# A change to a kernel

A Trainium2 kernel in raw Bass. Each change is traced through the code before it is run; then its result is given, and at the end why.

## The inputs

From the reference program:

~~~python
kernel_name = 'mk_gnn_resnorm_d2_gnn_r8_07e23e'
~~~

The reference program's inputs, by name, type and shape:

~~~text
x: float32 [6250, 128]
src: int32 [100000]
dst: int32 [100000]
edge_attr_16: float32 [100000, 16]
L0_gnn_Wl: float32 [3, 128, 128]
L0_gnn_bl: float32 [3, 128]
L0_gnn_Wr: float32 [3, 128, 128]
L1_gnn_Wf: float32 [128, 272]
L1_gnn_bf: float32 [128]
L1_gnn_Ws: float32 [128, 272]
L1_gnn_bs: float32 [128]
L1_gnn_bn_gamma: float32 [128]
L1_gnn_bn_beta: float32 [128]
L1_gnn_ln_gamma: float32 [128]
L1_gnn_ln_beta: float32 [128]
~~~

## The kernel

This version passes the check below. Parts that the changes do not touch are left out, as marked.

~~~python
import concourse.bass as bass
from concourse import mybir
from concourse.alu_op_type import AluOpType as ALU
from contextlib import ExitStack
P = 128
N = 6250
E = 100000
F = 128
ED = 16
NW = -(-N // P)
NP = NW * P
NT = -(-E // P)
EP = NT * P
G = 4
UB = 16
GB = UB // G
NS = -(-(NT + NW - 1) // UB) * UB
NG = NS // G
NC = -(-NS // P)
CW = 7
NCH = NW // CW
FA = F + 1
PAD = 1 << 20
EPS = 1e-5
assert NW == CW * NCH and EP == P * NT
def build_gnn(nc, x, xT, src, dst, ea, eaT, w0, bl, blT, w1, we, b1, bn, out):
    f32, i32, bf16 = mybir.dt.float32, mybir.dt.int32, mybir.dt.bfloat16
    ACT = mybir.ActivationFunctionType
    X = mybir.AxisListType.X
    ctx = ExitStack()
    with ctx:
        def sb(name, shape, dt=f32):
            return ctx.enter_context(nc.sbuf_tensor(name, shape, dt))
        def sem(name):
            return ctx.enter_context(nc.semaphore(name))
        def dram(name, shape, dt=f32):
            return nc.dram_tensor(name, shape, dt).ap()
        def every_partition(row, n):
            return bass.AP(row.tensor, row.offset, [[0, P], [1, n]])
        y_dram = dram("y_dram", (NP, F))
        q_dram = dram("q_dram", (NP, 2 * F))
        dst_sorted = dram("dst_sorted", (NT, P), i32)
        src_sorted = dram("src_sorted", (NT, P), i32)
        eaT_sorted = dram("eaT_sorted", (ED, EP))
        regs_dram = dram("regs_dram", (3, NC * P), i32)
        fb_dst = dram("fb_dst", (EP, 1), i32)
        fb_src = dram("fb_src", (EP, 1), i32)
        fb_ea = dram("fb_ea", (EP, ED))
        x_sb = sb("x_sb", [P, NW * F])
        acc = sb("acc", [P, NW * FA])
        pq = sb("pq", [P, NW * 2 * F])
        r_off = NW * F
        res = pq[:, r_off:2 * r_off]
        dlo = sb("dlo", [P, NC * P])
        srcs = sb("srcs", [P, NC * P], i32)
        regs = sb("regs", [1, 3 * NC * P], i32)
        xT_sb = acc[:, 0:NW * F]
        zero = sb("zero", [P, 1])
        iota = sb("iota", [P, P])
        ident = sb("ident", [P, P])
        ones = sb("ones", [P, P])
        mask = sb("mask", [P, P])
        w0_sb = sb("w0_sb", [P, 3, 2 * F])
        w1_sb = sb("w1_sb", [P, 4 * F])
        we_sb = sb("we_sb", [ED, 2 * F])
        blT_sb = sb("blT_sb", [P, 3])
        bl2 = sb("bl2", [P, F])
        b1_sb = sb("b1_sb", [P, 2 * F])
        bn_sb = sb("bn_sb", [P, 4, F])
        inv = sb("inv", [P, NW])
        cnt = sb("cnt", [P, NW])
        gath = sb("gath", [P, UB, 2 * F])
        msg = gath[:, :, 0:FA]
        qg = gath[:, :, :].rearrange("p (g t) f -> p g t f", t=G)
        idx = sb("idx", [P, UB], i32)
# ... lines 76 to 78 left out
        Y_STAGE, Q_STAGE = 1792, 1792
        oh4 = work[:, 3584:4096].rearrange("p (u f) -> p u f", f=P)
        tmp = work[:, 3584:4480].rearrange("p (u f) -> p u f", f=F)
        tmp2 = work[:, 4480:5376].rearrange("p (u f) -> p u f", f=F)
        x1c = work[:, 5376:6272].rearrange("p (u f) -> p u f", f=F)
        oh = work[:, 0:2048].rearrange("p (g t f) -> p g t f", g=GB, t=G)
        ohT = work[:, 2048:3072].rearrange("p (g t f) -> p g t f", g=2, t=G)
        pre = work[:, 3072:5120].rearrange("p (g t f) -> p g t f", g=2, t=G)
        lg = work[:, 5120:7168].rearrange("p (g t f) -> p g t f", g=2, t=G)
        sg = work[:, 7168:7680].rearrange("p (t f) -> p t f", t=G)
        sp_ = work[:, 7680:8192].rearrange("p (t f) -> p t f", t=G)
        mm = work[:, 8192:9216].rearrange("p (g t f) -> p g t f", g=2, t=G)
        ea_sb = sb("ea_sb", [ED, UB, P])
        mean = sb("mean", [P, F])
        bscale = sb("bscale", [P, F])
        small = sb("small", [P, 4, F])
        st6 = sb("st6", [P, CW, 6])
        mv = sb("mv", [P, CW, 2])
        ve = sb("ve", [P, CW])
        rs = sb("rs", [P, CW])
        rt = sb("rt", [P, CW])
        nm = sb("nm", [P, CW])
# ... lines 101 to 107 left out
        def part(n, dt=f32):
            v = pq[:, at[0]:at[0] + n]
            at[0] += n
            return v if dt == f32 else v.bitcast(dt)
        d_nat = part(NT + 1, i32)
        d_f = part(NT + 1)
        junk = part(NT)
        d_win = work[:, 5376:5376 + NT // 2].bitcast(bf16)
        d_rows = part(NC * P, i32)
        s_rows = part(NC * P, i32)
        d_rowsf = part(NC * P)
        s_rowsf = part(NC * P)
        assert at[0] <= r_off
        NB = NW + 1
        sch = sb("sch", [P, 20, 52])
        schi = sb("schi", [P, 4, 52], i32)
        kcol = sb("kcol", [P, NC])
        tki = sb("tki", [P, NC], i32)
        tabf = sb("tabf", [P, 3, NC])
        tabi = sb("tabi", [P, 3, NC], i32)
        flag = sb("flag", [P, 1], i32)
        tri = sb("tri", [P, P])
        fd = sb("fd", [P, 1], i32)
# ... lines 131 to 138 left out
        ps = ctx.enter_context(nc.psum_tensor("ps", [P, 8, 512], f32))
        ps_prod = ps[:, 0:4, :].rearrange("p b (h f) -> p (b h) f", h=2)
        ps_tr = ps[:, 4:8, :].rearrange("p b (h f) -> p (b h) f", h=4)
        ps_pre = ps[:, 0:4, :].rearrange("p (g b) (h f) -> p g (b h) f", g=2, h=2)
        ps_ohT = ps[:, 4:6, :].rearrange("p g (t f) -> p g t f", t=G)
        ps_agg = ps[:, 6:8, :].rearrange("p g (t f) -> p g t f", t=G)
        names = """const loads dnat w0_in xT_first xT_rest y_written products dve cnt S
            tki tab tab_back idx_given idx_sorted ea_sorted rows rowsf rows_tr dlo_ready srcs_ready
            fl f_onehot f_rank f_pos f_scattered f_done
            idx_ready onehots tiles_added tiles_summed h_ready h_transposed h_copied
            prod_act prod_dve var_z rs_z coef_z x1_ready x1_tr x1_copied x1_prod p_done q_staged q_written x_kept acc_clear
            qi oh1 oh_tr oh_copied pre_ready added absd expd logd diffd sigd spd msgd agg
            agg_added bn_sum bn_sq sq_ready sq_used cen_ready bv_var bv_rs
            passed y_free q_free o_free f_free h_scaled var_a rs_a coef_a normed_a a_used var_b rs_b coef_b o_ready o_written ones_col"""
        s = {n: sem("s_" + n) for n in names.split()}
        s_msg = [sem(f"s_msg{u}") for u in range(UB)]
        s_qg = [sem(f"s_qg{g}") for g in range(GB)]
        s_ea = [sem(f"s_ea{g}") for g in range(GB)]
        LOADS = 8
        FROM_ONE = ("products", "prod_act", "prod_dve", "h_copied", "x1_copied", "x1_prod", "h_transposed", "x1_tr", "x_kept", "o_ready", "spd", "msgd", "diffd", "y_free", "o_free", "f_free")
        block = ctx.enter_context(nc.Block())
        def alone(engine):
            engine.sem_inc(s["passed"], 1)
        PAIRS = [(0, 1), (2, 3), (4, 5), (6,)]
        QUADS = [(0, 1, 2, 3), (4, 5, 6)]
        XT_PARTS = [(0, 2), (2, NCH)]
        P_BANKS = (0, 1, 6, 7)
        def y_staged(slot, w=0, n=CW):
            return work[:, bass.ds(slot * (CW * F) + (Y_STAGE + w * F), n * F)].rearrange("p (u f) -> p u f", f=F)
        def q_staged(slot, w=0, n=CW):
            return work[:, bass.ds(slot * (CW * 2 * F) + (Q_STAGE + w * 2 * F), n * 2 * F)]\
                .rearrange("p (u f) -> p u f", f=2 * F)
        def chunk(t, it, n):
            return t[:, bass.ds(it * (CW * n), CW * n)].rearrange("p (u f) -> p u f", f=n)
        @block.sync
        def _(sp):
# ... lines 175 to 182 left out
            for part_, (c0, c1) in zip(("xT_first", "xT_rest"), XT_PARTS):
                sp.dma_start(xT_sb[:, c0 * CW * P:c1 * CW * P], xT[:, c0 * CW * P:c1 * CW * P]).then_inc(s[part_], 16)
            d2 = dst[0:EP].rearrange("(t e) -> t e", e=P)
            s2 = src[0:EP].rearrange("(t e) -> t e", e=P)
            sp.dma_start(dst_sorted, d2).then_inc(s["idx_given"], 16)
            sp.dma_start(src_sorted, s2).then_inc(s["idx_given"], 16)
            with sp.Fori(0, NCH) as it:
                sp.wait_ge(s["prod_act"], (it + 1) * 2 + 1)
                sp.dma_start(y_dram[bass.ds(it * (CW * P), CW * P), :].rearrange("(u p) f -> p u f", p=P),
                             y_staged(it % 2)).then_inc(s["y_written"], 16)
                sp.wait_ge(s["y_written"], (it + 1) * 16)
                sp.sem_inc(s["y_free"], 1)
            sp.wait_ge(s["tki"], 1)
            unsorted = sp.value_load(flag[0:1, 0:1], min_val=0, max_val=P)
            with sp.If(unsorted > 0):
                with sp.Fori(0, NT) as t:
                    sp.wait_ge(s["f_free"], t + 1)
                    with nc.allow_non_contiguous_dma(reason="a column of indices"):
                        sp.dma_start(fd[:, :], dst[bass.ds(t * P, P)].rearrange("(e o) -> e o", o=1)).then_inc(s["fl"], 16)
# ... lines 202 to 207 left out
                with nc.allow_non_contiguous_dma(reason="edge attributes transposed"):
                    for h in range(2):
                        sp.dma_start(eaT_sorted[:, h * EP // 2:(h + 1) * EP // 2],
                                     fb_ea[h * EP // 2:(h + 1) * EP // 2, :].rearrange("e k -> k e"))\
                            .then_inc(s["ea_sorted"], 16)
            sp.wait_ge(s["tab"], 1)
            with nc.allow_non_contiguous_dma(reason="the schedule, transposed"):
# ... lines 215 to 218 left out
            with sp.If(unsorted < 1):
                sp.wait_ge(s["rows"], 2 * NC * 16)
                for h in range(2):
                    sp.dma_start(eaT_sorted[:, h * EP // 2:(h + 1) * EP // 2],
                                 eaT[:, h * EP // 2:(h + 1) * EP // 2]).then_inc(s["ea_sorted"], 16)
            with sp.Fori(0, 2) as layer:
                with sp.Fori(0, NCH) as it:
                    sp.wait_ge(s["prod_act"], ((layer + 1) * NCH + it + 1) * 2 + 1)
                    sp.wait_ge(s["prod_dve"], ((layer + 1) * NCH + it + 1) * 2 + 1)
                    sp.dma_start(y_dram[bass.ds(it * (CW * P), CW * P), :].rearrange("(u p) f -> p u f", p=P),
                                 y_staged(it % 2)).then_inc(s["y_written"], 16)
                    sp.wait_ge(s["y_written"], ((layer + 1) * NCH + it + 1) * 16)
                    sp.sem_inc(s["y_free"], 1)
            with sp.Fori(0, NCH) as it:
                sp.wait_ge(s["q_staged"], (it + 1) * 4 + 2)
                sp.dma_start(q_dram[bass.ds(it * (CW * P), CW * P), :].rearrange("(u p) f -> p u f", p=P),
                             q_staged(it % 2)).then_inc(s["q_written"], 16)
                sp.wait_ge(s["q_written"], (it + 1) * 16)
                sp.sem_inc(s["q_free"], 1)
            sp.wait_ge(s["ea_sorted"], 32)
            tile_regs = [sp.alloc_register(f"sp_tile{u}") for u in range(UB)]
            with sp.Fori(0, NG // GB) as m:
                sp.reg_load(tile_regs, regs[0:1, bass.ds(m * UB + 2 * NC * P, UB)])
                cols = [sp.snap(r, min_val=0, max_val=EP - P) for r in tile_regs]
                for g in range(GB):
                    sp.wait_ge(s["pre_ready"], m * GB + g + 1)
                    alone(sp)
                    for t in range(G):
                        sp.dma_start(ea_sb[:, g * G + t, :], eaT_sorted[:, bass.ds(cols[g * G + t], P)])\
                            .then_inc(s_ea[g], 16)
            full = N // P // CW * CW
            with sp.Fori(0, NCH - 1) as it:
                sp.wait_ge(s["o_ready"], it + 1 + 1)
                sp.dma_start(out[bass.ds(it * (CW * P), CW * P), :].rearrange("(u p) f -> p u f", p=P), hr)\
                    .then_inc(s["o_written"], 16)
                sp.wait_ge(s["o_written"], (it + 1) * 16)
                sp.sem_inc(s["o_free"], 1)
            sp.wait_ge(s["o_ready"], NCH + 1)
            last = (NCH - 1) * CW * P
            nfull = (N - last) // P
# ... lines 259 to 264 left out
        def _(pool):
# ... lines 266 to 271 left out
            gp.iota(iota[:, :], pattern=[[1, P]], base=0, channel_multiplier=0,
                    allow_small_or_imprecise_dtypes=True).then_inc(s["const"], 1)
            gp.iota(kcol[:, :], pattern=[[P, NC]], base=0, channel_multiplier=1,
                    allow_small_or_imprecise_dtypes=True).then_inc(s["const"], 1)
            pool.wait_ge(s["const"], 6)
            gp.affine_select(out=ident[:, :], in_=ident[:, :], compare_op=ALU.not_equal, fill=1.0, base=0,
# ... lines 278 to 293 left out
                    pool.sem_inc(s["f_free"], 1)
# ... lines 295 to 300 left out
            def sage_gathers(layer):
                pool.wait_ge(s["y_written"], (layer + 1) * (NCH * 16))
                alone(pool)
                with pool.Fori(0, NS // UB) as it:
                    for half in range(2):
                        pool.wait_ge(s["idx_ready"], layer * (2 * NS // UB) + it * 2 + half + 1)
                        alone(pool)
                        for u in range(half * UB // 2, (half + 1) * UB // 2):
                            pool.indirect_dma_start(
                                msg[:, u, 0:F], None, y_dram,
                                bass.IndirectOffsetOnAxis(ap=idx[:, u:u + 1], axis=0)).then_inc(s_msg[u], 16)
# ... lines 312 to 316 left out
                gp.tensor_copy(chunk(x_sb, it, F), x1c).then_inc(s["x_kept"], 1)
# ... lines 318 to 344 left out
        def _(pe):
# ... lines 346 to 377 left out
            def sage_sums(layer):
                with pe.Fori(0, NS // UB) as it:
                    for u in range(UB):
                        step = layer * NS + it * UB + u
                        pe.wait_ge(s_msg[u], layer * (NS // UB * 16) + (it + 1) * 16)
                        pe.wait_ge(s["onehots"], step + 1)
                        pe.wait_ge(s["tiles_added"], step + 1)
                        te.matmul(ps[:, u % 4, 0:FA], lhsT=oh4[:, u % 4, :], rhs=msg[:, u, :],
                                  start=True, stop=True).then_inc(s["tiles_summed"], 1)
            def sage_layer(layer):
                sage_sums(layer)
                pe.wait_ge(s["tiles_added"], (layer + 1) * NS + 4)
                alone(pe)
                with pe.Fori(0, NCH) as it:
                    c = layer * NCH + it
                    for k, wins in enumerate(QUADS):
                        pe.wait_ge(s["h_ready"], c * CW + wins[-1] + 1)
                        pe.wait_ge(s["h_copied"], c * 2 + 1)
                        for u in wins:
                            last = te.transpose(ps_tr[:, u, :], hr[:, u, :], ident[:, :])
                        last.then_inc(s["h_transposed"], 1)
                    for b, wins in enumerate(PAIRS):
                        pe.wait_ge(s["h_copied"], c * 2 + b // 2 + 1 + 1)
                        pe.wait_ge(s["prod_dve"] if b % 2 else s["prod_act"], (c + NCH) * 2 + 1)
                        for u in wins:
                            last = te.matmul(ps_prod[:, u, :], lhsT=hT[:, u, :],
                                             rhs=w0_sb[:, bass.ds(layer + 1, 1), :].rearrange("p a n -> p (a n)"),
                                             start=True, stop=True)
                        last.then_inc(s["products"], 1)
            with pe.Fori(0, 2) as layer:
                sage_layer(layer)
            sage_sums(2)
            pe.wait_ge(s["tiles_added"], 3 * NS + 4)
            with pe.Fori(0, NCH) as it:
                pe.wait_ge(s["x1_ready"], it + 1)
                pe.wait_ge(s["x1_copied"], it * 2 + 1)
                for wins in QUADS:
                    for u in wins:
                        last = te.transpose(ps_tr[:, u, :], x1c[:, u, :], ident[:, :])
                    last.then_inc(s["x1_tr"], 1)
                for b, wins in enumerate(PAIRS):
                    pe.wait_ge(s["x1_copied"], it * 2 + b // 2 + 1 + 1)
                    pe.wait_ge(s["p_done"], it * 4 + b + 1)
                    pe.wait_ge(s["q_staged"], it * 4 + b + 1)
                    for h in range(2):
                        for u in wins:
                            last = te.matmul(ps[:, 2 + b % 2 if h else P_BANKS[b], u % 2 * 2 * F:(u % 2 + 1) * 2 * F],
                                             lhsT=hT[:, u, :],
                                             rhs=w1_sb[:, h * 2 * F:(h + 1) * 2 * F], start=True, stop=True)
                    last.then_inc(s["x1_prod"], 1)
            pe.wait_ge(s["p_done"], NCH * 4 + 4)
            pe.wait_ge(s["q_staged"], NCH * 4 + 2)
            w_regs = [pe.alloc_register(f"pe_w{u}") for u in range(UB)]
            def load_windows(first):
                pe.reg_load(w_regs, regs[0:1, bass.ds(first + NC * P, UB)])
                return [pe.snap(r, min_val=0, max_val=(NW - 1) * 2 * F) for r in w_regs]
            def ok(g):
                return not isinstance(g, int) or 0 <= g < NG
            def conv_step(j, slot, m, wins, shift):
                g = j - 1
                if ok(g):
                    pe.wait_ge(s["oh_copied"], g + 3)
                    pe.wait_ge(s_ea[(slot - 1) % GB], ((g // GB if isinstance(g, int) else m - (1 if slot == 0 else 0)) + 1) * 64)
                    pe.wait_ge(s["added"], g + 3)
                    for t in range(G):
                        o = ps_pre[:, (slot - 1) % 2, t, :]
                        te.matmul(o, lhsT=ohT[:, (slot - 1) % 2, t, :],
                                  rhs=pq[:, bass.ds(wins[(slot - shift) * G + t], 2 * F)],
                                  start=True, stop=False)
                        last = te.matmul(o, lhsT=ea_sb[:, (slot - 1) % GB * G + t, :], rhs=we_sb[:, :],
                                         start=False, stop=True)
                    last.then_inc(s["pre_ready"], 1)
                if ok(j):
                    pe.wait_ge(s["oh1"], j + 1)
                    pe.wait_ge(s["oh_copied"], j + 1)
                    for t in range(G):
                        last = te.transpose(ps_ohT[:, slot % 2, t, :], oh[:, slot, t, :], ident[:, :])
                    last.then_inc(s["oh_tr"], 1)
                g = j - 3
                if ok(g):
                    pe.wait_ge(s["msgd"], g + 1 + 1)
                    pe.wait_ge(s["agg_added"], g * G + G)
                    for t in range(G):
# ... lines 461 to 471 left out
            for j in range(NG, NG + GB):
                conv_step(j, j % GB, NG // GB, wins, 0)
            pe.wait_ge(s["agg_added"], NS + 8)
            a3 = acc[:, :].rearrange("p (w f) -> p w f", f=FA)
            for w in range(0, NW, 4):
# ... lines 477 to 487 left out
        def _(act):
# ... lines 489 to 493 left out
            act.dma_start(w1_sb[:, :], w1).then_inc(s["loads"], 16)
            act.dma_start(we_sb[:, :], we).then_inc(s["loads"], 16)
            half = NW // 2 * P
            xv = x.rearrange("(w p) f -> p w f", p=P)
# ... lines 498 to 500 left out
            def first_products(it):
                act.wait_ge(s["products"], (it + 1) * 4 + 1)
                sc.copy(y_staged(it % 2), ps_prod[:, 0:CW, 0:F]).then_inc(s["prod_act"], 2)
                sc.copy(chunk(res, it, F), ps_prod[:, 0:CW, F:2 * F]).then_inc(s["prod_dve"], 2)
            first_products(0)
            with act.Fori(1, NCH) as it:
                act.wait_ge(s["y_free"], it)
                first_products(it)
            act.wait_ge(s["rows_tr"], 1)
            act.wait_ge(s["loads"], LOADS * 16)
            sc.copy(dlo[:, :], ps_tr[:, 0:NC, :].rearrange("p c e -> p (c e)")).then_inc(s["dlo_ready"], 1)
            act.wait_ge(s["srcs_ready"], 1)
            def sage_indices(layer):
                with act.Fori(0, NS // UB) as it:
                    for half in range(2):
                        at_ = it * UB + half * (UB // 2)
                        act.wait_ge(s["tiles_summed"], layer * NS + at_ + UB // 2)
                        sc.copy(idx[:, half * UB // 2:(half + 1) * UB // 2], srcs[:, bass.ds(at_, UB // 2)])\
                            .then_inc(s["idx_ready"], 1)
            with act.Fori(0, 2) as layer:
                sage_indices(layer)
                with act.Fori(0, NCH) as it:
                    c = layer * NCH + it
                    act.wait_ge(s["products"], (c + NCH) * 4 + 1)
                    for k, wins in enumerate(QUADS):
                        act.wait_ge(s["h_transposed"], c * 2 + k + 1 + 1)
                        alone(act)
                        sc.activation(hT[:, wins[0]:wins[-1] + 1, :], ps_tr[:, wins[0]:wins[-1] + 1, :], ACT.Relu,
                                      bias=blT_sb[:, bass.ds(layer, 1)]).then_inc(s["h_copied"], 1)
                    act.wait_ge(s["y_free"], c + NCH)
                    for b in (0, 2):
                        act.wait_ge(s["products"], (c + NCH) * 4 + b + 1 + 1)
                        w, n = PAIRS[b][0], len(PAIRS[b])
                        sc.copy(y_staged(it % 2, w, n), ps_prod[:, w:w + n, 0:F])
                        sc.copy(res[:, bass.ds(it * (CW * F) + w * F, n * F)].rearrange("p (u f) -> p u f", f=F),
                                ps_prod[:, w:w + n, F:2 * F]).then_inc(s["prod_act"], 1)
            sage_indices(2)
            act.preload_act_table_set("natural_log_exp_and_others")
            def inverse_deviation(k, n, ve_, rs_, used):
                act.wait_ge(s["var_" + k], n + 1)
                if not isinstance(n, int) or n > 0:
                    act.wait_ge(s[used[0]], n + used[1])
                sc.activation(rs_[:, :], ve_[:, :], ACT.Ln).then_inc(s["rs_" + k], 1)
                act.wait_ge(s["rs_" + k], n * 2 + 1)
                sc.activation(rs_[:, :], rs_[:, :], ACT.Exp, scale=-0.5).then_inc(s["rs_" + k], 1)
            def apply_norm(out_, in_, rs_, nm_):
                for u in range(CW):
                    last = sc.activation(out_[:, u, :], in_[:, u, :], ACT.Identity, bias=nm_[:, u:u + 1],
                                         scale=rs_[:, u:u + 1])
                return last
            def norm_x1(it):
                inverse_deviation("z", it, ve, rs, ("x1_ready", 0))
                act.wait_ge(s["coef_z"], it + 1)
                act.wait_ge(s["x_kept"], it + 1)
                act.wait_ge(s["x1_tr"], it * 2 + 1)
                apply_norm(x1c, hr, rs, nm).then_inc(s["x1_ready"], 1)
            def copy_q(it, last):
                act.wait_ge(s["x1_prod"], it * 4 + 1)
                for k, wins in enumerate(QUADS):
                    act.wait_ge(s["x1_tr"], it * 2 + k + 1 + 1)
                    sc.copy(hT[:, wins[0]:wins[-1] + 1, :], ps_tr[:, wins[0]:wins[-1] + 1, :]).then_inc(s["x1_copied"], 1)
                act.wait_ge(s["q_free"], it + 1)
                for b, wins in enumerate(PAIRS):
                    n = len(wins)
                    if b == 2 and not last:
                        norm_x1(it + 1)
                    act.wait_ge(s["x1_prod"], it * 4 + b + 1 + 1)
                    sc.copy(q_staged(it % 2, wins[0], n),
                            ps[:, 2 + b % 2, 0:n * 2 * F].rearrange("p (u f) -> p u f", f=2 * F)).then_inc(s["q_staged"], 1)
# ... lines 570 to 573 left out
            def ok(g):
                return not isinstance(g, int) or 0 <= g < NG
            def indices(g, slot):
                act.wait_ge(s["added"], g + 1)
                sc.copy(idx[:, slot * G:(slot + 1) * G], srcs[:, bass.ds(g * G, G)]).then_inc(s["qi"], 1)
            def conv_step(j, slot):
                g = j - 2
                if ok(g):
                    act.wait_ge(s["added"], g + 5)
                    if not isinstance(g, int) or g >= 1:
                        act.wait_ge(s["spd"], g)
                    log_ = lg[:, slot % 2, :, :]
                    sc.activation(log_, pre[:, slot % 2, :, :], ACT.Abs).then_inc(s["absd"], 1)
                if ok(j - 3):
                    act.wait_ge(s["diffd"], j - 3 + 2)
                    sc.activation(sg, sg, ACT.Exp).then_inc(s["sigd"], 1)
                if ok(g):
                    act.wait_ge(s["absd"], g + 1)
                    sc.activation(log_, log_, ACT.Exp, scale=-1.0).then_inc(s["expd"], 1)
                    act.wait_ge(s["expd"], g + 1)
                    sc.activation(log_, log_, ACT.Ln, bias=1.0).then_inc(s["logd"], 1)
                if ok(j + 2) and ok(j):
                    indices(j + 2, (slot + 2) % GB)
# ... lines 597 to 644 left out
        def _(dve):
# ... lines 646 to 648 left out
            def link(ins):
                chain[0] += 1
                ins.then_inc(s["dve"], 1)
                dve.wait_ge(s["dve"], base_chain[0] + chain[0])
            def in_loop(i, per_turn, before):
                base_chain[0] = before + i * per_turn
                chain[0] = 0
            S0, S_, AF, BF, NE, NN, ONE, C50, D50, DD, IND, KR, TK, WK, W128, JK = range(16)
            def row(r, a=0, b=NB):
                return sch[:, r, a:b]
# ... lines 659 to 707 left out
            with dve.If(unsorted > 0):
                with dve.Fori(0, NT) as t:
# ... lines 710 to 726 left out
                    v.tensor_copy(fpos[:, :], fcol[:, 2:3]).then_inc(s["f_pos"], 1)
            dve.wait_ge(s["products"], NCH * 4 + 1)
            v.memset(acc[:, :], 0.0).then_inc(s["acc_clear"], 1)
            dve.wait_ge(s["rows"], 2 * NC * 16)
# ... lines 731 to 736 left out
            dve.wait_ge(s["dlo_ready"], 1)
            dve.wait_ge(s["tab_back"], 64)
            dve.wait_ge(s["acc_clear"], 1)
            dve.wait_ge(s["loads"], LOADS * 16)
            w_regs = [dve.alloc_register(f"dve_w{u}") for u in range(UB)]
            a3 = acc[:, :].rearrange("p (w f) -> p w f", f=FA)
            def load_windows(first):
                dve.reg_load(w_regs, regs[0:1, bass.ds(first, UB)])
                return [dve.snap(r, min_val=0, max_val=(NW - 1) * FA) for r in w_regs]
            def sage_adds(layer):
                with dve.Fori(0, NS // UB) as it:
                    wins = load_windows(it * UB)
                    first = layer * NS + it * UB
                    def onehot(u):
                        dve.wait_ge(s["tiles_summed"], first + u + 13)
                        v.tensor_scalar(oh4[:, u % 4, :], iota[:, :], dlo[:, bass.ds(it * UB + u, 1)], None,
                                        ALU.is_equal).then_inc(s["onehots"], 1)
                    onehot(0)
                    onehot(1)
                    for u in range(UB):
                        if u + 2 < UB:
                            onehot(u + 2)
                        dve.wait_ge(s["tiles_summed"], first + u + 17)
                        dve.wait_ge(s["tiles_added"], first + u + 4)
                        a = acc[:, bass.ds(wins[u], FA)]
                        v.tensor_tensor(a, a, ps[:, u % 4, 0:FA], ALU.add).then_inc(s["tiles_added"], 1)
            def inverse_counts(layer):
                dve.wait_ge(s["tiles_added"], (layer + 1) * NS + 4)
                link(v.tensor_scalar(cnt[:, :], a3[:, :, F], 1.0, None, ALU.max))
                link(v.reciprocal(inv[:, :], cnt[:, :]))
                alone(dve)
            n_links = chain[0]
            with dve.Fori(0, 2) as layer:
                in_loop(layer, 2, n_links)
                sage_adds(layer)
                inverse_counts(layer)
                dve.wait_ge(s["prod_act"], (layer + 1) * (NCH * 2) + 1)
                dve.wait_ge(s["prod_dve"], (layer + 1) * (NCH * 2) + 1)
                alone(dve)
                def new_h(it):
                    c = layer * NCH + it
                    dve.wait_ge(s["h_transposed"], c * 2 + 1)
                    for u in range(CW):
                        w = it * CW + u
                        v.scalar_tensor_tensor(
                            out=hr[:, u, :], in0=acc[:, bass.ds(w * FA, F)], scalar=inv[:, bass.ds(w, 1)],
                            in1=res[:, bass.ds(w * F, F)], op0=ALU.mult, op1=ALU.add).then_inc(s["h_ready"], 1)
                    dve.wait_ge(s["h_ready"], (c + 1) * CW)
                    v.tensor_copy(acc[:, bass.ds(it * (CW * FA), CW * FA)], zero[:, :].to_broadcast([P, CW * FA]))\
                        .then_inc(s["acc_clear"], 1)
                def copy_products(it):
                    c = layer * NCH + it
                    dve.wait_ge(s["y_free"], c + NCH)
                    for b in (1, 3):
                        dve.wait_ge(s["products"], (c + NCH) * 4 + b + 1 + 1)
                        w, n = PAIRS[b][0], len(PAIRS[b])
                        v.tensor_copy(y_staged(it % 2, w, n), ps_prod[:, w:w + n, 0:F])
                        v.tensor_copy(res[:, bass.ds(it * (CW * F) + w * F, n * F)].rearrange("p (u f) -> p u f", f=F),
                                      ps_prod[:, w:w + n, F:2 * F]).then_inc(s["prod_dve"], 1)
                new_h(0)
                with dve.Fori(1, NCH) as it:
                    new_h(it)
                    copy_products(it - 1)
                copy_products(NCH - 1)
                dve.wait_ge(s["acc_clear"], (layer + 1) * NCH + 1)
            n_links += 4
            in_loop(0, 0, n_links)
            link(v.tensor_tensor(x_sb[:, :].rearrange("p (u f) -> p u f", f=F),
                                 x_sb[:, :].rearrange("p (u f) -> p u f", f=F),
                                 bl2[:, :].unsqueeze(1).to_broadcast([P, NW, F]), ALU.add))
            sage_adds(2)
            inverse_counts(2)
            dve.wait_ge(s["prod_act"], 3 * NCH * 2 + 1)
            dve.wait_ge(s["prod_dve"], 3 * NCH * 2 + 1)
            n_links += 3
            def statistics(k, src_, st, mv_, ve_):
                for u in range(CW):
                    last = v.bn_stats(st[:, u, :], src_[:, u, :])
                link(last)
                alone(dve)
                for u in range(CW):
                    last = v.bn_aggr(mv_[:, u, :], st[:, u, :])
                link(last)
                v.tensor_scalar(ve_[:, :], mv_[:, :, 1], EPS, None, ALU.add).then_inc(s["var_" + k], 1)
            def coefficients(k, n, mv_, ve_, rs_, nm_):
                dve.wait_ge(s["var_" + k], n + 1)
                dve.wait_ge(s["rs_" + k], (n + 1) * 2)
                newton(rs_[:, :], ve_[:, :], rt[:, :])
                v.scalar_tensor_tensor(out=nm_[:, :], in0=mv_[:, :, 0], scalar=-1.0, in1=rs_[:, :], op0=ALU.mult,
                                       op1=ALU.mult).then_inc(s["coef_" + k], 1)
            def newton(y, var_, t):
                link(v.tensor_tensor(t, y, y, ALU.mult))
                link(v.tensor_tensor(t, t, var_, ALU.mult))
                link(v.tensor_scalar(t, t, -0.5, 1.5, ALU.mult, ALU.add))
                link(v.tensor_tensor(y, y, t, ALU.mult))
            per = 8
            def new_x1(it):
                in_loop(it, per, n_links)
                if not isinstance(it, int) or it > 1:
                    add_b1(it - 2)
                if not isinstance(it, int) or it > 0:
                    dve.wait_ge(s["x1_ready"], it)
                for u in range(CW):
                    w = it * CW + u
                    last = v.scalar_tensor_tensor(
                        out=hr[:, u, :], in0=acc[:, bass.ds(w * FA, F)], scalar=inv[:, bass.ds(w, 1)],
                        in1=res[:, bass.ds(w * F, F)], op0=ALU.mult, op1=ALU.add)
                link(last)
                link(v.tensor_tensor(hr, hr, chunk(x_sb, it, F), ALU.add))
                statistics("z", hr, st6, mv, ve)
                coefficients("z", it, mv, ve, rs, nm)
                v.tensor_copy(acc[:, bass.ds(it * (CW * FA), CW * FA)], zero[:, :].to_broadcast([P, CW * FA]))\
                    .then_inc(s["acc_clear"], 1)
                assert chain[0] == per, chain[0]
            def add_b1(it):
                for b, wins in enumerate(PAIRS):
                    n = len(wins)
                    dve.wait_ge(s["x1_prod"], it * 4 + b + 1 + 1)
                    v.tensor_tensor(
                        pq[:, bass.ds(it * (CW * 2 * F) + wins[0] * 2 * F, n * 2 * F)].rearrange("p (u f) -> p u f", u=n),
                        ps[:, P_BANKS[b], 0:n * 2 * F].rearrange("p (u f) -> p u f", u=n),
                        b1_sb[:, :].unsqueeze(1).to_broadcast([P, n, 2 * F]), ALU.add).then_inc(s["p_done"], 1)
            new_x1(0)
            new_x1(1)
            with dve.Fori(2, NCH) as it:
                new_x1(it)
            add_b1(NCH - 2)
            add_b1(NCH - 1)
            n_links += per * NCH
            dve.wait_ge(s["acc_clear"], 3 * NCH + 1)
            dve.wait_ge(s["x_kept"], NCH + 1)
            dve.wait_ge(s["q_written"], NCH * 16)
            def ok(g):
                return not isinstance(g, int) or 0 <= g < NG
            def conv_step(j, slot, m, wins):
                def add_sum(t):
                    g = j - 4
                    if ok(g):
                        if t == 0:
                            dve.wait_ge(s["agg"], g + 5)
                        dve.wait_ge(s["agg_added"], g * G + t + 8)
                        a = acc[:, bass.ds(wins[slot * G + t], F)]
                        v.tensor_tensor(a, a, ps_agg[:, slot % 2, t, :], ALU.add).then_inc(s["agg_added"], 1)
                g = j - 2
                if ok(g):
# ... lines 882 to 884 left out
                    if not isinstance(g, int) or g >= 1:
                        dve.wait_ge(s["spd"], g)
                        dve.wait_ge(s["diffd"], g)
                    v.tensor_tensor(pre[:, slot % 2, :, :], ps_pre[:, slot % 2, :, :], qg[:, (slot - 2) % GB, :, :],
                                    ALU.add).then_inc(s["added"], 1)
# ... lines 890 to 892 left out
                if ok(g):
                    dve.wait_ge(s["logd"], g + 1)
                    dve.wait_ge(s["msgd"], g + 1)
                    v.scalar_tensor_tensor(out=sg, in0=pre_[:, :, 0:F], scalar=0.0, in1=log_[:, :, 0:F],
                                           op0=ALU.min, op1=ALU.subtract).then_inc(s["diffd"], 1)
                add_sum(1)
                if ok(g):
                    v.scalar_tensor_tensor(out=sp_, in0=pre_[:, :, F:2 * F], scalar=0.0, in1=log_[:, :, F:2 * F],
                                           op0=ALU.max, op1=ALU.add).then_inc(s["spd"], 1)
                add_sum(2)
                if ok(j):
# ... lines 904 to 908 left out
                if ok(g):
                    dve.wait_ge(s["sigd"], g + 1)
                    dve.wait_ge(s["spd"], g + 2)
                    dve.wait_ge(s["agg"], g + 3)
                    v.tensor_tensor(mm[:, (slot - 3) % 2, :, :], sg, sp_, ALU.mult).then_inc(s["msgd"], 1)
            for j in range(GB):
                conv_step(j, j, 0, None)
# ... lines 916 to 930 left out
            NQ = -(-NW // 4)
# ... lines 932 to 968 left out
_INS = ["x", "xT", "src", "dst", "ea", "eaT", "w0", "bl", "blT", "w1", "we", "b1", "bn"]
def kernel(**inputs):
# ... lines 971 to 975 left out
    def padded(v, n, fill=0):
        return np.concatenate([v, np.full((n - v.shape[0],) + v.shape[1:], fill, v.dtype)])
# ... lines 978 to 993 left out
    for name in _INS:
        v = np.ascontiguousarray(arrays[name])
        ins[f"in_{name}"] = v
        args.append(nc.dram_tensor(f"in_{name}", v.shape, mybir.dt.from_np(v.dtype), kind="ExternalInput").ap())
    out = nc.dram_tensor("out", (N, F), mybir.dt.from_np(np.dtype(f)), kind="ExternalOutput").ap()
# ... lines 999 to 1002 left out
~~~

## The check

Each version is built for the chip and then run in the instruction-level simulator with its race detector on. The run must end, and the outputs must be finite and agree with the reference within bounds. A version can fail by a data race, a semaphore race, a deadlock, NaN or inf, wrong values, a read of memory that it has not written, or a refusal by the build. The simulator fills memory that was never written with NaN and refuses most reads of bytes that still belong to an earlier tile.

## Change 1, to the kernel above

~~~diff
--- before.py
+++ after.py
@@ -20,8 +20,12 @@
 CW = 7
 NCH = NW // CW
 FA = F + 1
+EA_TURNS = 46
+EA_C = EP * ED // P // EA_TURNS
+EA_GROUPS = [(0, 0), (0, 1), (0, 2), (1, 0), (1, 1), (1, 2), (2, 0), (2, 1)]
 PAD = 1 << 20
 EPS = 1e-5
+assert EP * ED == P * EA_TURNS * EA_C and EA_TURNS < NS // UB
 assert NW == CW * NCH and EP == P * NT
 def build_gnn(nc, x, xT, src, dst, ea, eaT, w0, bl, blT, w1, we, b1, bn, out):
     f32, i32, bf16 = mybir.dt.float32, mybir.dt.int32, mybir.dt.bfloat16
@@ -42,6 +46,7 @@
         dst_sorted = dram("dst_sorted", (NT, P), i32)
         src_sorted = dram("src_sorted", (NT, P), i32)
         eaT_sorted = dram("eaT_sorted", (ED, EP))
+        ea_parts = dram("ea_parts", (len(EA_GROUPS) * ED, EP), bf16)
         regs_dram = dram("regs_dram", (3, NC * P), i32)
         fb_dst = dram("fb_dst", (EP, 1), i32)
         fb_src = dram("fb_src", (EP, 1), i32)
@@ -63,6 +68,8 @@
         w0_sb = sb("w0_sb", [P, 3, 2 * F])
         w1_sb = sb("w1_sb", [P, 4 * F])
         we_sb = sb("we_sb", [ED, 2 * F])
+        we_part = sb("we_part", [ED, 3, 2 * F], bf16)
+        we_rows = sb("we_rows", [P, 2 * F], bf16)
         blT_sb = sb("blT_sb", [P, 3])
         bl2 = sb("bl2", [P, F])
         b1_sb = sb("b1_sb", [P, 2 * F])
@@ -88,7 +95,7 @@
         sg = work[:, 7168:7680].rearrange("p (t f) -> p t f", t=G)
         sp_ = work[:, 7680:8192].rearrange("p (t f) -> p t f", t=G)
         mm = work[:, 8192:9216].rearrange("p (g t f) -> p g t f", g=2, t=G)
-        ea_sb = sb("ea_sb", [ED, UB, P])
+        ea_sb = sb("ea_sb", [P, UB, P], bf16)
         mean = sb("mean", [P, F])
         bscale = sb("bscale", [P, F])
         small = sb("small", [P, 4, F])
@@ -118,6 +125,9 @@
         d_rowsf = part(NC * P)
         s_rowsf = part(NC * P)
         assert at[0] <= r_off
+        ea_part = [pq[:, 1024 + k * EA_C // 2:1024 + (k + 1) * EA_C // 2].bitcast(bf16) for k in range(3)]
+        def ea_chunk(n):
+            return pq[:, bass.ds(n % 2 * EA_C, EA_C)]
         NB = NW + 1
         sch = sb("sch", [P, 20, 52])
         schi = sb("schi", [P, 4, 52], i32)
@@ -147,6 +157,7 @@
             fl f_onehot f_rank f_pos f_scattered f_done
             idx_ready onehots tiles_added tiles_summed h_ready h_transposed h_copied
             prod_act prod_dve var_z rs_z coef_z x1_ready x1_tr x1_copied x1_prod p_done q_staged q_written x_kept acc_clear
+            ea_in ea_1 ea_r1 ea_2 ea_r2 ea_3 ea_written ea_free we_split we_in
             qi oh1 oh_tr oh_copied pre_ready added absd expd logd diffd sigd spd msgd agg
             agg_added bn_sum bn_sq sq_ready sq_used cen_ready bv_var bv_rs
             passed y_free q_free o_free f_free h_scaled var_a rs_a coef_a normed_a a_used var_b rs_b coef_b o_ready o_written ones_col"""
@@ -155,7 +166,7 @@
         s_qg = [sem(f"s_qg{g}") for g in range(GB)]
         s_ea = [sem(f"s_ea{g}") for g in range(GB)]
         LOADS = 8
-        FROM_ONE = ("products", "prod_act", "prod_dve", "h_copied", "x1_copied", "x1_prod", "h_transposed", "x1_tr", "x_kept", "o_ready", "spd", "msgd", "diffd", "y_free", "o_free", "f_free")
+        FROM_ONE = ("products", "prod_act", "prod_dve", "h_copied", "x1_copied", "x1_prod", "h_transposed", "x1_tr", "x_kept", "o_ready", "ea_free", "spd", "msgd", "diffd", "y_free", "o_free", "f_free")
         block = ctx.enter_context(nc.Block())
         def alone(engine):
             engine.sem_inc(s["passed"], 1)
@@ -229,13 +240,37 @@
                                  y_staged(it % 2)).then_inc(s["y_written"], 16)
                     sp.wait_ge(s["y_written"], ((layer + 1) * NCH + it + 1) * 16)
                     sp.sem_inc(s["y_free"], 1)
+            sp.wait_ge(s["we_split"], 1)
+            for k, (_, part_) in enumerate(EA_GROUPS):
+                sp.dma_start(we_rows[k * ED:(k + 1) * ED, :], we_part[:, part_, :]).then_inc(s["we_in"], 16)
+            sp.wait_ge(s["ea_sorted"], 32)
+            ea_flat = eaT_sorted.rearrange("k e -> (k e)").rearrange("(p c) -> p c", p=P)
+            parts_flat = ea_parts.rearrange("(g k) e -> g (k e)", k=ED).rearrange("g (p c) -> g p c", p=P)
+            for n in range(2):
+                sp.dma_start(ea_chunk(n), ea_flat[:, n * EA_C:(n + 1) * EA_C]).then_inc(s["ea_in"], 16)
+                sp.wait_ge(s["ea_in"], (n + 1) * 16)
+            def store_parts(n):
+                for part_, ready in enumerate(("ea_1", "ea_2", "ea_3")):
+                    sp.wait_ge(s[ready], n + 1)
+                    for k, (mine, _) in enumerate(EA_GROUPS):
+                        if mine == part_:
+                            sp.dma_start(parts_flat[k, :, bass.ds(n * EA_C, EA_C)], ea_part[part_])\
+                                .then_inc(s["ea_written"], 16)
+                sp.wait_ge(s["ea_written"], (n + 1) * (16 * len(EA_GROUPS)))
+                sp.sem_inc(s["ea_free"], 1)
+            with sp.Fori(0, EA_TURNS - 2) as n:
+                store_parts(n)
+                sp.dma_start(ea_chunk(n), ea_flat[:, bass.ds((n + 2) * EA_C, EA_C)]).then_inc(s["ea_in"], 16)
+                sp.wait_ge(s["ea_in"], (n + 3) * 16)
+                alone(sp)
+            store_parts(EA_TURNS - 2)
+            store_parts(EA_TURNS - 1)
             with sp.Fori(0, NCH) as it:
                 sp.wait_ge(s["q_staged"], (it + 1) * 4 + 2)
                 sp.dma_start(q_dram[bass.ds(it * (CW * P), CW * P), :].rearrange("(u p) f -> p u f", p=P),
                              q_staged(it % 2)).then_inc(s["q_written"], 16)
                 sp.wait_ge(s["q_written"], (it + 1) * 16)
                 sp.sem_inc(s["q_free"], 1)
-            sp.wait_ge(s["ea_sorted"], 32)
             tile_regs = [sp.alloc_register(f"sp_tile{u}") for u in range(UB)]
             with sp.Fori(0, NG // GB) as m:
                 sp.reg_load(tile_regs, regs[0:1, bass.ds(m * UB + 2 * NC * P, UB)])
@@ -244,7 +279,7 @@
                     sp.wait_ge(s["pre_ready"], m * GB + g + 1)
                     alone(sp)
                     for t in range(G):
-                        sp.dma_start(ea_sb[:, g * G + t, :], eaT_sorted[:, bass.ds(cols[g * G + t], P)])\
+                        sp.dma_start(ea_sb[:, g * G + t, :], ea_parts[:, bass.ds(cols[g * G + t], P)])\
                             .then_inc(s_ea[g], 16)
             full = N // P // CW * CW
             with sp.Fori(0, NCH - 1) as it:
@@ -425,6 +460,7 @@
                                              lhsT=hT[:, u, :],
                                              rhs=w1_sb[:, h * 2 * F:(h + 1) * 2 * F], start=True, stop=True)
                     last.then_inc(s["x1_prod"], 1)
+            pe.wait_ge(s["we_in"], 16 * len(EA_GROUPS))
             pe.wait_ge(s["p_done"], NCH * 4 + 4)
             pe.wait_ge(s["q_staged"], NCH * 4 + 2)
             w_regs = [pe.alloc_register(f"pe_w{u}") for u in range(UB)]
@@ -444,7 +480,7 @@
                         te.matmul(o, lhsT=ohT[:, (slot - 1) % 2, t, :],
                                   rhs=pq[:, bass.ds(wins[(slot - shift) * G + t], 2 * F)],
                                   start=True, stop=False)
-                        last = te.matmul(o, lhsT=ea_sb[:, (slot - 1) % GB * G + t, :], rhs=we_sb[:, :],
+                        last = te.matmul(o, lhsT=ea_sb[:, (slot - 1) % GB * G + t, :], rhs=we_rows[:, :],
                                          start=False, stop=True)
                     last.then_inc(s["pre_ready"], 1)
                 if ok(j):
@@ -510,13 +546,26 @@
             act.wait_ge(s["loads"], LOADS * 16)
             sc.copy(dlo[:, :], ps_tr[:, 0:NC, :].rearrange("p c e -> p (c e)")).then_inc(s["dlo_ready"], 1)
             act.wait_ge(s["srcs_ready"], 1)
-            def sage_indices(layer):
-                with act.Fori(0, NS // UB) as it:
+            def ea_first_part(n):
+                act.wait_ge(s["ea_in"], (n + 1) * 16)
+                act.wait_ge(s["ea_free"], n + 1)
+                alone(act)
+                sc.copy(ea_part[0], ea_chunk(n)).then_inc(s["ea_1"], 1)
+            def ea_next_part(n, k):
+                act.wait_ge(s[f"ea_r{k}"], n + 1)
+                alone(act)
+                sc.copy(ea_part[k], ea_chunk(n)).then_inc(s[f"ea_{k + 1}"], 1)
+            def sage_indices(layer, a=0, b=NS // UB, first_part=False, other_parts=False):
+                with act.Fori(a, b) as it:
                     for half in range(2):
                         at_ = it * UB + half * (UB // 2)
                         act.wait_ge(s["tiles_summed"], layer * NS + at_ + UB // 2)
                         sc.copy(idx[:, half * UB // 2:(half + 1) * UB // 2], srcs[:, bass.ds(at_, UB // 2)])\
                             .then_inc(s["idx_ready"], 1)
+                        if other_parts:
+                            ea_next_part(it - 1, half + 1)
+                    if first_part:
+                        ea_first_part(it)
             with act.Fori(0, 2) as layer:
                 sage_indices(layer)
                 with act.Fori(0, NCH) as it:
@@ -534,7 +583,10 @@
                         sc.copy(y_staged(it % 2, w, n), ps_prod[:, w:w + n, 0:F])
                         sc.copy(res[:, bass.ds(it * (CW * F) + w * F, n * F)].rearrange("p (u f) -> p u f", f=F),
                                 ps_prod[:, w:w + n, F:2 * F]).then_inc(s["prod_act"], 1)
-            sage_indices(2)
+            sage_indices(2, 0, 1, first_part=True)
+            sage_indices(2, 1, EA_TURNS, first_part=True, other_parts=True)
+            sage_indices(2, EA_TURNS, EA_TURNS + 1, other_parts=True)
+            sage_indices(2, EA_TURNS + 1)
             act.preload_act_table_set("natural_log_exp_and_others")
             def inverse_deviation(k, n, ve_, rs_, used):
                 act.wait_ge(s["var_" + k], n + 1)
@@ -743,8 +795,12 @@
             def load_windows(first):
                 dve.reg_load(w_regs, regs[0:1, bass.ds(first, UB)])
                 return [dve.snap(r, min_val=0, max_val=(NW - 1) * FA) for r in w_regs]
-            def sage_adds(layer):
-                with dve.Fori(0, NS // UB) as it:
+            def ea_rest(n, k):
+                dve.wait_ge(s[f"ea_{k}"], n + 1)
+                alone(dve)
+                v.tensor_tensor(ea_chunk(n), ea_chunk(n), ea_part[k - 1], ALU.subtract).then_inc(s[f"ea_r{k}"], 1)
+            def sage_adds(layer, a=0, b=NS // UB, split=False):
+                with dve.Fori(a, b) as it:
                     wins = load_windows(it * UB)
                     first = layer * NS + it * UB
                     def onehot(u):
@@ -760,6 +816,8 @@
                         dve.wait_ge(s["tiles_added"], first + u + 4)
                         a = acc[:, bass.ds(wins[u], FA)]
                         v.tensor_tensor(a, a, ps[:, u % 4, 0:FA], ALU.add).then_inc(s["tiles_added"], 1)
+                        if split and u % (UB // 2) == UB // 2 - 1:
+                            ea_rest(it, u // (UB // 2) + 1)
             def inverse_counts(layer):
                 dve.wait_ge(s["tiles_added"], (layer + 1) * NS + 4)
                 link(v.tensor_scalar(cnt[:, :], a3[:, :, F], 1.0, None, ALU.max))
@@ -804,11 +862,18 @@
             link(v.tensor_tensor(x_sb[:, :].rearrange("p (u f) -> p u f", f=F),
                                  x_sb[:, :].rearrange("p (u f) -> p u f", f=F),
                                  bl2[:, :].unsqueeze(1).to_broadcast([P, NW, F]), ALU.add))
-            sage_adds(2)
+            for k in range(3):
+                last = v.tensor_copy(we_part[:, k, :], we_sb[:, :])
+                if k < 2:
+                    link(last)
+                    link(v.tensor_tensor(we_sb[:, :], we_sb[:, :], we_part[:, k, :], ALU.subtract))
+            last.then_inc(s["we_split"], 1)
+            sage_adds(2, 0, EA_TURNS, split=True)
+            sage_adds(2, EA_TURNS)
             inverse_counts(2)
             dve.wait_ge(s["prod_act"], 3 * NCH * 2 + 1)
             dve.wait_ge(s["prod_dve"], 3 * NCH * 2 + 1)
-            n_links += 3
+            n_links += 7
             def statistics(k, src_, st, mv_, ve_):
                 for u in range(CW):
                     last = v.bn_stats(st[:, u, :], src_[:, u, :])
@@ -856,6 +921,7 @@
                         pq[:, bass.ds(it * (CW * 2 * F) + wins[0] * 2 * F, n * 2 * F)].rearrange("p (u f) -> p u f", u=n),
                         ps[:, P_BANKS[b], 0:n * 2 * F].rearrange("p (u f) -> p u f", u=n),
                         b1_sb[:, :].unsqueeze(1).to_broadcast([P, n, 2 * F]), ALU.add).then_inc(s["p_done"], 1)
+            dve.wait_ge(s["ea_free"], EA_TURNS + 1)
             new_x1(0)
             new_x1(1)
             with dve.Fori(2, NCH) as it:
~~~

### Trace

1. Hunks in order.
 - Constants: EA_TURNS=46, EA_C, and 8 pairs in EA_GROUPS.
 - New DRAM `ea_parts` (128, EP) bf16.
 - New SBUF `we_part` and `we_rows`; `ea_sb` becomes [128,16,128] bf16.
 - Views `ea_part` and `ea_chunk` in `pq`; ten semaphores; `ea_free` joins FROM_ONE.
 - SP: builds `we_rows`, streams chunks, stores parts. The `ea_sorted` wait moves up, and the `ea_sb` source changes.
 - PE: waits `we_in`; rhs is `we_rows`.
 - ACT: parts are copied inside layer 2's index loop.
 - DVE: `we_sb` split, `ea_rest`, `n_links += 7`, wait on `ea_free`.

2. Sizes. NW=49, NT=782, EP=100096, NS=832, NS//UB=52. EP*ED/128=12512, and 12512/46=272=EA_C exactly; 46<52. Both asserts hold. `ea_sb` falls from 8192 to 4096 B per partition, while `we_part` adds 1536 and `we_rows` 512, so SBUF use shrinks by 2048 B. The printed semaphores total about 124, against the 256 on the core, of which some are reserved.

3. Views. `ea_chunk` covers fp32 columns 0..543 of `pq`. `ea_part[k]` covers 136 words from 1024+136k, that is 272 bf16 each, ending at 1432. The two do not overlap. `res` starts at 6272. The older tenants of 0..1432 are `d_nat` (0..782) and part of `d_f` (783..1565), used while the schedule is made. Could one still be read? SP first loads after `we_split`, which DVE raises after two whole layers, and after waits on `prod_act` for those layers. The dlo and schedule waits precede those layers, so the old data is dead. Some readers sit in omitted lines.

4. Weights. DVE waited `loads` ≥ 128 before the layers, so `we_sb` is there. k=0: copy, link, subtract, link; k=1 the same; k=2: copy with `we_split`. Every same-engine read-after-write goes through a link wait, which the Trainium skill (VectorE page) requires, since the drain alone does not protect it. Links: 1 for x_sb, 4 here, 2 in `inverse_counts`: 7, matching `n_links += 7`. Eight SP DMAs fill partitions 0..127 of `we_rows`; PE waits 16*8=128, the full count of all of them.

5. Layout. `eaT_sorted` flat index k*EP+e equals p*12512+c. `parts_flat[k]` views group k's 16 rows in the same flat order, so column e of row g*16+k holds the right part. The last chunk starts at 45*272=12240 and ends at 12512, in bounds. Loop `n` reaches 43, loading chunk 45. Both halves of `eaT_sorted` are complete before the read: the wait for 32 precedes it, and each branch issues two DMAs.

6. Operand check. The second matmul has lhsT [128,128] bf16 and rhs [128,256] bf16; its contraction runs over 8 groups × 16 attributes. The output is fp32 PSUM, half a bank, following the one-hot matmul with `start=True`. Dtypes agree within each instruction. The pairs cover all products except (2,2), of relative order 2^-32; residuals of bf16 rounding are carried by the subtractions. No precision is lost that matters. ACT's SBUF copies to bf16 and DVE's mixed subtract are in SBUF at partition 0, with legal alignment (word 1024+136k).

7. Is there a cycle among ACT, DVE and SP? `tiles_summed` appears biased by 16, since DVE waits `first+u+17` for tile u.
 - Turn 0, ACT: halves 0 and 1 need no new tile. `ea_first_part(0)` needs `ea_in` 16 and `ea_free` 1 (initial), giving `ea_1`=1.
 - Turn 0, DVE: after u=7 it waits `ea_1`≥1, subtracts, raises `ea_r1`=1. After u=15 it waits `ea_2`≥1.
 - ACT turn 1, half 0: waits `tiles_summed` ≥ 2*NS+24, that is 8 tiles of turn 0, already summed since DVE added tile 7. Then `ea_r1`≥1, copy, `ea_2`=1. DVE proceeds and raises `ea_r2`=1.
 - ACT turn 1, half 1: 16 tiles are summed, `ea_r2`≥1, `ea_3`=1. Then `ea_first_part(1)` needs `ea_free`≥2.
 - SP: `store_parts(0)` has `ea_1`, `ea_2`, `ea_3`, stores 8, waits 128, raises `ea_free`=2.
 The order closes with no circle.

8. Middle trip, 20. DVE's u=7 stop needs `ea_1`≥21: ACT's turn 20 needs 320 tiles of the layer, `ea_r2`≥20 from the end of DVE turn 19, `ea_free`≥21 from `store_parts(19)`, and chunk 20, loaded after `store_parts(18)`. All come earlier. Last: DVE's turn 45 needs `ea_2`≥46 from ACT turn 46, half 0, which is in `sage_indices(2, EA_TURNS, EA_TURNS + 1, other_parts=True)` with `it-1`=45. `ea_3`=46 comes from half 1. Turns 47..51 follow without parts.

9. Overwrites. Does SP reload a chunk too early? Chunk n+2 goes into n's slot after `wait ea_3 ≥ n+1` in `store_parts(n)`; `ea_3` follows ACT's last read, which followed `ea_r2`, DVE's last write. `ea_part[0]` of n+1 is written after `ea_free`≥n+2, by which the stores have landed; ACT has also passed `ea_r2` of n, so DVE's reads are over. `ea_part[1]` and `[2]` come later on ACT, behind the same wait. DVE's second subtract reads its first result through `ea_r1`→ACT→`ea_2`. No gap.

10. Semaphore counts. `ea_in` has one DMA in flight at a time, since SP waits before each next load: 16, 32, then (n+3)*16. `ea_written` has up to eight in flight, but the only wait asks for all that were issued, (n+1)*128. The DMA page warns about partial counts on a shared semaphore; a full total cannot be met early. `ea_1` to `ea_3`, `ea_r1` and `ea_r2` each have one incrementer. The moved `ea_sorted` wait asks for its full count.

11. Handover of `pq`. `add_b1` overwrites columns 0 onward. DVE first waits `ea_free` ≥ 47 = 1 initial + 46 stores, and SP's stores need nothing that `new_x1` gives. ACT's last read of a chunk precedes `ea_3`, hence that value. SP reaches the `q_staged` loop only afterwards; ACT would merely wait on `q_free`. `ea_sb` loads follow all stores of `ea_parts` on SP after their full wait, and `pre_ready` still guards its reuse. Source bounds are 0..EP-P; each group still gives 64 to `s_ea`.

12. Weighing. The setting of FROM_ONE's initial values is in omitted lines, as is part of conv_step, and neither printed use contradicts the change. The riskiest new access is the DMA refilling `ea_chunk(n)` while ACT and DVE share it; `sp.wait_ge(s[ready], n + 1)` on `ea_3` closes it. The forecast is a pass.

Verdict before the run: it passes the check (chance of passing: 88 in 100).

### Result

The version passed the check.

## Why change 1 passed

A near version failed with a data race:

~~~text
RaceCondition: Single-core race (core 0)
WRITE(pq) without proper synchronization with prior op READ(pq) that updates s_ea_written to 5808, but this WRITE only waited on s_ea_written >= 5760. The prior op is SDMA packets on HWDGE queue of SP (qSPDynamicHW) engines 0,1,2,3,4,5,6,7,8,9,10,11,12,13,14,15 (#449 on engine 0).
Prior Instruction I-330 :  SP DMACopy out=[dt.bfloat16@ea_parts_set+3215312:[[12512, 128], [1, 272]]] in=[dt.bfloat16@pq_set+2048:[[25088, 128], [1, 272]]] queue=qSPDynamicHW mode=Copy oob_is_err=True cce_op=AluOpType.bypass single_packet=False ant_dge_precooked=True  update:S[s_ea_written]+=16
[cut]
~~~

From that version to this one:

~~~diff
--- before.py
+++ after.py
@@ -922,4 +922,5 @@
                         ps[:, P_BANKS[b], 0:n * 2 * F].rearrange("p (u f) -> p u f", u=n),
                         b1_sb[:, :].unsqueeze(1).to_broadcast([P, n, 2 * F]), ALU.add).then_inc(s["p_done"], 1)
+            dve.wait_ge(s["ea_free"], EA_TURNS + 1)
             new_x1(0)
             new_x1(1)
~~~

The easiest place to break is the handover of `pq` at the end of the split. SP still streams `ea_part` out of `pq` while DVE goes on to `new_x1`, which from its third call on runs `add_b1`, and `add_b1` writes the same columns. The line that holds it is `dve.wait_ge(s["ea_free"], EA_TURNS + 1)`: 47 is the initial 1 plus 46 turns, and SP increments `ea_free` only after `sp.wait_ge(s["ea_written"], (n + 1) * (16 * len(EA_GROUPS)))`.

The near version lacks only that line. Its message places the read at `pq_set+2048` in bf16 elements, which is fp32 column 1024, `ea_part[0]`. The output offset 3215312 is 2\*16\*100096 + 45\*272: group 2, chunk 45, the last turn. Turn 45 starts at 45\*128 = 5760, and its third store reaches 5808. The writer knew only 5760, which ACT's `ea_free` wait for chunk 45 supplies, passed on through `ea_2`.

The writing instruction is cut off. It is likely `add_b1(0)`, whose columns 0 to 1791 cover 1024 to 1159. Its waits on `x1_prod` order nothing after the last stores.

The deciding rule comes from the code and the message: a compute engine that overwrites a DMA's source must be ordered after that DMA, here by a wait that covers that DMA's own full increment. The DMA page agrees that only the full count shows completion.

On a chip. No chip run of this version is shown, and a pass in the simulator leaves that open.

The trace in hindsight. The forecast was right. Step 11 decided it: it names the `pq` handover and the wait for 47 = 1 + 46, exactly what the near version lacks. Step 12 then ranks the refill of `ea_chunk(n)` as the "riskiest new access"; the broken neighbour was the overwrite of `ea_part[0]` after turn 45.

Step 2 says "about 124"; the printed names give 98, plus 16 + 4 + 4, so 122, still under the 256 on the core, of which some are reserved.

Recounted and correct: 272, 2048 B saved, 7 links, 320 tiles in turn 20, `ea_free` ≥ 21, and 128 per turn for `ea_written`.

The run settles the doubts about a cycle and about `pq` reuse in the simulator. Steps 3 and 12 rested partly on left-out lines: other readers of the old `pq` tenants, and how FROM_ONE sets initial values.

To carry over. When scratch for a DMA pipeline is carved from a buffer that a later phase overwrites, check that the first overwriting engine waits for the last turn's stores, not only for the count that the pipeline's inner waits already imply.
